# Score maxima in one pass over all eight heads: key staging, byte masks and the loop bookkeeping of `score_maxima`

A Trainium2 kernel in raw Bass, reviewed for correctness before it was run.

## The reference

~~~python
import numpy as np
import jax
import jax.numpy as jnp
def _softmax(x, axis=-1):
    return jax.nn.softmax(x, axis=axis)
def _gelu(x):
    return jax.nn.gelu(x, approximate=True)
def _silu(x):
    return jax.nn.silu(x)
def _sigmoid(x):
    return jax.nn.sigmoid(x)
def _layernorm(x, axis=-1, eps=1e-05):
    m = jnp.mean(x, axis=axis, keepdims=True)
    v = jnp.var(x, axis=axis, keepdims=True)
    return (x - m) / jnp.sqrt(v + eps)
def _scatter_add(tgt, idx, src, axis=0):
    return tgt.at[idx].add(src)
def _segment_sum(src, seg, n):
    return jax.ops.segment_sum(src, seg, n)
kernel_name = 'mk_gnn_resnorm_d4_gnn_r32_ae50f5'
def setup_inputs(seed: int=0):
    np.random.seed(seed)
    _w = jnp.asarray
    def _rec_inputs():
        import jax
        import jax.numpy as jnp
        _gk = jax.random.key(seed)
        x = -0.000202 + 1 * jax.random.normal(jax.random.fold_in(_gk, 1), (3125, 128), jnp.float32)
        src = jax.random.randint(jax.random.fold_in(_gk, 2), (100000,), 0, 3125, jnp.int32)
        dst = jnp.minimum((3125 * jax.random.uniform(jax.random.fold_in(_gk, 3), (100000,)) ** 2.0).astype(jnp.int32), 99999)
        _o = jnp.argsort(dst, stable=True)
        src = src[_o]
        dst = dst[_o]
        edge_type_500 = jax.random.randint(jax.random.fold_in(_gk, 14), (100000,), 0, 500, jnp.int32)
        return (x, src, dst, edge_type_500)
    x, src, dst, edge_type_500 = _rec_inputs()
    def _L0_gnn_setup():
        import jax, jax.numpy as jnp
        import numpy as np
        N_NODES = 50000
        N_EDGES = 18750
        N_RELS = 500
        D = 128
        key = jax.random.key(seed)
        ks = jax.random.split(key, 8)
        h = jax.random.normal(ks[0], (N_NODES, D), dtype=jnp.float32)
        norm = jax.random.uniform(ks[1], (N_NODES, 1), dtype=jnp.float32)
        rel_emb = jax.random.normal(ks[2], (N_RELS, D), dtype=jnp.float32)
        lim = np.sqrt(6.0 / (D + D)) * np.sqrt(2.0)
        W_neighbor = jax.random.uniform(ks[3], (D, D), dtype=jnp.float32, minval=-lim, maxval=lim)
        loop_weight = jax.random.uniform(ks[4], (D, D), dtype=jnp.float32, minval=-lim, maxval=lim)
        edge_src = jax.random.randint(ks[5], (N_EDGES,), 0, N_NODES, dtype=jnp.int64 if jax.config.jax_enable_x64 else jnp.int32)
        edge_dst = jax.random.randint(ks[6], (N_EDGES,), 0, N_NODES, dtype=edge_src.dtype)
        edge_type = jax.random.randint(ks[7], (N_EDGES,), 0, N_RELS, dtype=edge_src.dtype)
        return {'h': h, 'norm': norm, 'rel_emb': rel_emb, 'W_neighbor': W_neighbor, 'loop_weight': loop_weight, 'edge_src': edge_src, 'edge_dst': edge_dst, 'edge_type': edge_type}
    _L0_gnn_all = _L0_gnn_setup()
    _L0_gnn_in = {k: v for k, v in _L0_gnn_all.items() if k in ('rel_emb', 'W_neighbor', 'loop_weight')}
    del _L0_gnn_all
    def _L1_gnn_setup():
        import jax, jax.numpy as jnp
        import numpy as np
        N = 50000
        E = 25000
        F = 128
        UNITS = 128
        ATT_UNITS = 128
        HEADS = 8
        def segment_softmax(scores, seg, num_segments):
            smax = jax.ops.segment_max(scores, seg, num_segments=num_segments)
            sexp = jnp.exp(scores - smax[seg])
            ssum = jax.ops.segment_sum(sexp, seg, num_segments=num_segments)
            return sexp / ssum[seg]
        key = jax.random.key(seed)
        ks = jax.random.split(key, 6)
        s = 1.0 / np.sqrt(F).astype(np.float32)
        return {'x': jax.random.normal(ks[0], (N, F), dtype=jnp.float32), 'edge_index': jax.random.randint(ks[1], (2, E), 0, N, dtype=jnp.int32), 'query_kernel': jax.random.normal(ks[2], (F, ATT_UNITS), dtype=jnp.float32) * s, 'query_bias': jnp.zeros((ATT_UNITS,), jnp.float32), 'key_kernel': jax.random.normal(ks[3], (F, ATT_UNITS), dtype=jnp.float32) * s, 'key_bias': jnp.zeros((ATT_UNITS,), jnp.float32), 'kernel': jax.random.normal(ks[4], (F, UNITS), dtype=jnp.float32) * s, 'bias': jnp.zeros((UNITS,), jnp.float32)}
    _L1_gnn_all = _L1_gnn_setup()
    _L1_gnn_in = {k: v for k, v in _L1_gnn_all.items() if k in ('query_kernel', 'query_bias', 'key_kernel', 'key_bias', 'kernel', 'bias')}
    del _L1_gnn_all
    def _L2_gnn_setup():
        import jax, jax.numpy as jnp
        import numpy as np
        N_NODES = 3125
        N_EDGES = 50000
        D_IN = 128
        D_OUT = 128
        key = jax.random.key(seed)
        k1, k2, k3, k4 = jax.random.split(key, 4)
        feat = jax.random.normal(k1, (N_NODES, D_IN), dtype=jnp.float32)
        weight = jax.random.normal(k2, (D_IN, D_OUT), dtype=jnp.float32) * (1.0 / np.sqrt(D_IN))
        src = jax.random.randint(k3, (N_EDGES,), 0, N_NODES, dtype=jnp.int64)
        dst = jax.random.randint(k4, (N_EDGES,), 0, N_NODES, dtype=jnp.int64)
        return {'feat': feat, 'weight': weight, 'src': src, 'dst': dst}
    _L2_gnn_all = _L2_gnn_setup()
    _L2_gnn_in = {k: v for k, v in _L2_gnn_all.items() if k in ('weight',)}
    del _L2_gnn_all
    def _L3_gnn_setup():
        import jax, jax.numpy as jnp
        import numpy as np
        N_NODES = 50000
        def _gcn_norm(edge_index, num_nodes):
            loop = jnp.arange(num_nodes, dtype=edge_index.dtype)
            src = jnp.concatenate([edge_index[0], loop])
            dst = jnp.concatenate([edge_index[1], loop])
            deg = jax.ops.segment_sum(jnp.ones_like(dst, dtype=jnp.float32), dst, num_segments=num_nodes)
            dinv = jnp.where(deg > 0, jax.lax.rsqrt(deg), 0.0)
            norm = dinv[src] * dinv[dst]
            return (src, dst, norm)
        def _gcn_layer(x, W, b, src, dst, norm, num_nodes):
            h = x @ W
            msg = h[src] * norm[:, None]
            agg = jax.ops.segment_sum(msg, dst, num_segments=num_nodes)
            return agg + b
        key = jax.random.key(seed)
        ks = jax.random.split(key, 5)
        N, E, F, H, O = (N_NODES, 25000, 128, 128, 128)
        x = jax.random.normal(ks[0], (N, F), dtype=jnp.float32)
        edge_index = jax.random.randint(ks[1], (2, E), 0, N, dtype=jnp.int64)
        W1 = jax.random.normal(ks[2], (F, H), dtype=jnp.float32) * (1.0 / np.sqrt(F))
        b1 = jnp.zeros((H,), dtype=jnp.float32)
        W2 = jax.random.normal(ks[3], (H, O), dtype=jnp.float32) * (1.0 / np.sqrt(H))
        b2 = jnp.zeros((O,), dtype=jnp.float32)
        return {'x': x, 'edge_index': edge_index, 'W1': W1, 'b1': b1, 'W2': W2, 'b2': b2}
    _L3_gnn_all = _L3_gnn_setup()
    _L3_gnn_in = {k: v for k, v in _L3_gnn_all.items() if k in ('W1', 'b1', 'W2', 'b2')}
    del _L3_gnn_all
    return {'x': x, 'src': src, 'dst': dst, 'edge_type_500': edge_type_500, 'L0_gnn_rel_emb': _L0_gnn_in['rel_emb'], 'L0_gnn_W_neighbor': _L0_gnn_in['W_neighbor'], 'L0_gnn_loop_weight': _L0_gnn_in['loop_weight'], 'L1_gnn_query_kernel': _L1_gnn_in['query_kernel'], 'L1_gnn_query_bias': _L1_gnn_in['query_bias'], 'L1_gnn_key_kernel': _L1_gnn_in['key_kernel'], 'L1_gnn_key_bias': _L1_gnn_in['key_bias'], 'L1_gnn_kernel': _L1_gnn_in['kernel'], 'L1_gnn_bias': _L1_gnn_in['bias'], 'L2_gnn_weight': _L2_gnn_in['weight'], 'L3_gnn_W1': _L3_gnn_in['W1'], 'L3_gnn_b1': _L3_gnn_in['b1'], 'L3_gnn_W2': _L3_gnn_in['W2'], 'L3_gnn_b2': _L3_gnn_in['b2']}
def reference(x, src, dst, edge_type_500, L0_gnn_rel_emb, L0_gnn_W_neighbor, L0_gnn_loop_weight, L1_gnn_query_kernel, L1_gnn_query_bias, L1_gnn_key_kernel, L1_gnn_key_bias, L1_gnn_kernel, L1_gnn_bias, L2_gnn_weight, L3_gnn_W1, L3_gnn_b1, L3_gnn_W2, L3_gnn_b2):
    import jax
    import jax.numpy as jnp
    def _L0_gnn_ref(h, norm, rel_emb, W_neighbor, loop_weight, edge_src, edge_dst, edge_type):
        import jax, jax.numpy as jnp
        import numpy as np
        N_NODES = 50000
        N_EDGES = 18750
        N_RELS = 500
        D = 128
        loop_message = h @ loop_weight
        relation = rel_emb[edge_type]
        node = h[edge_src]
        msg = (node + relation) @ W_neighbor
        agg = jax.ops.segment_sum(msg, edge_dst, num_segments=h.shape[0])
        node_repr = agg * norm
        node_repr = jax.nn.relu(node_repr + loop_message)
        return node_repr
    def _L1_gnn_ref(x, edge_index, query_kernel, query_bias, key_kernel, key_bias, kernel, bias):
        import jax, jax.numpy as jnp
        import numpy as np
        N = 50000
        E = 25000
        F = 128
        UNITS = 128
        ATT_UNITS = 128
        HEADS = 8
        def segment_softmax(scores, seg, num_segments):
            smax = jax.ops.segment_max(scores, seg, num_segments=num_segments)
            sexp = jnp.exp(scores - smax[seg])
            ssum = jax.ops.segment_sum(sexp, seg, num_segments=num_segments)
            return sexp / ssum[seg]
        num_nodes = x.shape[0]
        loop = jnp.arange(num_nodes, dtype=edge_index.dtype)
        row = jnp.concatenate([edge_index[0], loop])
        col = jnp.concatenate([edge_index[1], loop])
        Q = jax.nn.relu(x @ query_kernel + query_bias)[row]
        K = jax.nn.relu(x @ key_kernel + key_bias)[col]
        V = (x @ kernel)[col]
        Qh = Q.reshape(-1, HEADS, ATT_UNITS // HEADS)
        Kh = K.reshape(-1, HEADS, ATT_UNITS // HEADS)
        att = jnp.sum(Qh * Kh, axis=-1)
        alpha = segment_softmax(att, row, num_nodes)
        Vh = V.reshape(-1, HEADS, UNITS // HEADS)
        msg = Vh * alpha[:, :, None]
        out = jax.ops.segment_sum(msg, row, num_segments=num_nodes)
        out = out.reshape(num_nodes, UNITS)
        out = out + bias
        return out
    def _L2_gnn_ref(feat, weight, src, dst):
        import jax, jax.numpy as jnp
        import numpy as np
        N_NODES = 3125
        N_EDGES = 50000
        D_IN = 128
        D_OUT = 128
        n = feat.shape[0]
        ones = jnp.ones(src.shape[0], dtype=feat.dtype)
        out_deg = jnp.clip(jax.ops.segment_sum(ones, src, num_segments=n), 1.0)
        feat_src = feat * (out_deg ** (-0.5))[:, None]
        agg = jax.ops.segment_sum(feat_src[src], dst, num_segments=n)
        rst = agg @ weight
        in_deg = jnp.clip(jax.ops.segment_sum(ones, dst, num_segments=n), 1.0)
        rst = rst * (in_deg ** (-0.5))[:, None]
        return rst
    def _L3_gnn_ref(x, edge_index, W1, b1, W2, b2):
        import jax, jax.numpy as jnp
        import numpy as np
        N_NODES = 50000
        def _gcn_norm(edge_index, num_nodes):
            loop = jnp.arange(num_nodes, dtype=edge_index.dtype)
            src = jnp.concatenate([edge_index[0], loop])
            dst = jnp.concatenate([edge_index[1], loop])
            deg = jax.ops.segment_sum(jnp.ones_like(dst, dtype=jnp.float32), dst, num_segments=num_nodes)
            dinv = jnp.where(deg > 0, jax.lax.rsqrt(deg), 0.0)
            norm = dinv[src] * dinv[dst]
            return (src, dst, norm)
        def _gcn_layer(x, W, b, src, dst, norm, num_nodes):
            h = x @ W
            msg = h[src] * norm[:, None]
            agg = jax.ops.segment_sum(msg, dst, num_segments=num_nodes)
            return agg + b
        N = x.shape[0]
        src, dst, norm = _gcn_norm(edge_index, N)
        x = jax.nn.relu(_gcn_layer(x, W1, b1, src, dst, norm, N))
        x = _gcn_layer(x, W2, b2, src, dst, norm, N)
        return x
    edge_index = jnp.stack([src, dst])
    deg = jnp.maximum(jax.ops.segment_sum(jnp.ones(dst.shape, jnp.float32), dst, num_segments=3125), 1.0)
    deg_isqrt = deg ** (-0.5)
    x = _layernorm(x + _L0_gnn_ref(x, deg_isqrt[:, None], L0_gnn_rel_emb, L0_gnn_W_neighbor, L0_gnn_loop_weight, src, dst, edge_type_500), axis=-1)
    x = _layernorm(x + _L1_gnn_ref(x, edge_index, L1_gnn_query_kernel, L1_gnn_query_bias, L1_gnn_key_kernel, L1_gnn_key_bias, L1_gnn_kernel, L1_gnn_bias), axis=-1)
    x = _layernorm(x + _L2_gnn_ref(x, L2_gnn_weight, src, dst), axis=-1)
    x = _layernorm(x + _L3_gnn_ref(x, edge_index, L3_gnn_W1, L3_gnn_b1, L3_gnn_W2, L3_gnn_b2), axis=-1)
    return x
_drawn_inputs = setup_inputs
def setup_inputs(seed=0):
    import zlib
    import numpy as np
    out = dict(_drawn_inputs(seed))
    spreads = {'L1_gnn_query_bias': (0.0, 0.1),
     'L1_gnn_key_bias': (0.0, 0.304),
     'L1_gnn_bias': (0.0, 0.1),
     'L3_gnn_b1': (0.0, 0.1),
     'L3_gnn_b2': (0.0, 0.1)}
    factors = {}
    for name, (base, spread) in spreads.items():
        noise = np.random.default_rng([zlib.crc32(name.encode()), seed]).standard_normal(out[name].shape)
        drawn = base * np.exp(spread * noise) if base else spread * noise
        out[name] = jnp.asarray(drawn.astype(out[name].dtype))
    for name, factor in factors.items():
        out[name] = (out[name] * factor).astype(out[name].dtype)
    return out
~~~

## The kernel before

This version passed the check below.

Parts that the change does not touch are left out, as marked.

~~~python
import concourse.bass as bass
from concourse import mybir
from contextlib import ExitStack
F32, BF16, F16, I32 = mybir.dt.float32, mybir.dt.bfloat16, mybir.dt.float16, mybir.dt.int32
ALU = mybir.AluOpType
ACT = mybir.ActivationFunctionType
AX = mybir.AxisListType
ds = bass.ds
N = 3125
E = 100000
D = 128
P = 128
NREL = 500
SB = -(-N // P)
TB = -(-NREL // P)
CW = 448
NC = -(-N // CW)
NP = NC * CW
EPS = 1e-5
RB = 112
RPC = CW // RB
NRB = NP // RB
W = 12
ND = SB * P
TG = 112
NG = 7
NT = TG * NG
TF = E // P
TR = E - TF * P
T = 4
NU = NT // T
NH = 3
G = 3
WG = 32
NTG = -(-E // (P * G))
QJ = 9
QP = NTG * G // QJ
EDGE = 32
BB = 12
BG = BB * T // G
NBODY = NTG // BG
HOT = T * (WG * (SB + TB) + 2 * P)
NZ = sum(len({(T * r + u) % G for r in range(h, NH * G, NH)} & {0}) for h in range(NH) for u in range(T))
# ... lines 44 to 62 left out
def allocate(nc, ctx):
    m = Mem()
    sb = lambda name, shape, dt: ctx.enter_context(nc.sbuf_tensor(name, shape, dt))
# ... lines 66 to 68 left out
    m.passed = ctx.enter_context(nc.semaphore("passed"))
    m.minus_half = sb("minus_half", [P, NRB], F32)
    m.ps = ctx.enter_context(nc.psum_tensor("ps", [P, 8, 512], F32))
    m.bank = [m.ps[:, i, :] for i in range(8)]
    return m
def edge_tables(nc, m, src, dst, typ, base_d, ends_d, t):
    with ExitStack() as ctx:
        sb = lambda name, shape, dt: ctx.enter_context(nc.sbuf_tensor(name, shape, dt))
        flat = m.at[:, :, :].rearrange("p b d -> p (b d)")[0:TG, :].bitcast(F32)
        size, at = NG * P, [0]
        def carve(k, dt):
            at[0] += k * size
            return flat[:, at[0] - k * size:at[0]].bitcast(dt).rearrange("p (k g e) -> p k g e", k=k, e=P)
# ... lines 82 to 100 left out
        loaded = ctx.enter_context(nc.semaphore("edges_loaded"))
        based = ctx.enter_context(nc.semaphore("bases_stored"))
        baseb = ctx.enter_context(nc.semaphore("bases_back"))
        ready = ctx.enter_context(nc.semaphore("tables_ready"))
        mnready = ctx.enter_context(nc.semaphore("mins_ready"))
        idr = ctx.enter_context(nc.semaphore("ident_ready"))
        turned = ctx.enter_context(nc.semaphore("tables_turned"))
        freed = ctx.enter_context(nc.semaphore("banks_freed"))
        dstep = ctx.enter_context(nc.semaphore("dve_step"))
        judged = ctx.enter_context(nc.semaphore("order_judged"))
        zeroed = ctx.enter_context(nc.semaphore("pool_step"))
# ... lines 112 to 223 left out
        def _(pe):
# ... lines 225 to 235 left out
            pe.wait_ge(judged, 1)
            nc.tensor.transpose(m.bank[7][0:1, 0:QP], worst[:, 0:1], m.ident[0:QP, 0:QP]).then_inc(turned, 1)
def count_edges(nc, m, t):
    with ExitStack() as ctx:
        sb = lambda name, shape, dt: ctx.enter_context(nc.sbuf_tensor(name, shape, dt))
# ... lines 241 to 245 left out
        cleared, col_ready, mm_done, evac, bank_free, any_keys, any_hot, any_used, any_copied = \
            (ctx.enter_context(nc.semaphore(n)) for n in names)
        block = ctx.enter_context(nc.Block())
        NW = -(-N // W)
        SA = 512 // WG
# ... lines 251 to 254 left out
        def _(v):
# ... lines 256 to 307 left out
            with v.Else():
                FAR = 10000.0
# ... lines 310 to 407 left out
def column_sums(nc, m, t, rel, aggr_d, deg_d):
    with ExitStack() as ctx:
        sb = lambda name, shape, dt: ctx.enter_context(nc.sbuf_tensor(name, shape, dt))
# ... lines 411 to 415 left out
        sem = lambda name: ctx.enter_context(nc.semaphore(name))
# ... lines 417 to 423 left out
        def _(sp):
# ... lines 425 to 428 left out
            deg = deg_d.rearrange("(a n) -> a n", a=1)
            sp.dma_start(deg[:, NP:ND], tail[:, :]).then_inc(turned, 16)
            sp.wait_ge(turned, 16)
            for c in range(NC):
# ... lines 433 to 435 left out
            with nc.allow_non_contiguous_dma(reason="one short vector"):
                sp.dma_start(m.in_norm[:, :], deg_d[0:NP].rearrange("(b p) -> p b", p=RB)).then_inc(turned, 16)
            for c in range(NC):
                sp.wait_ge(copied, c + 1)
# ... lines 440 to 516 left out
SG = 5
NSG = SB // SG
def graph_conv(nc, m, tag, x, scale, weight, post, out, residual=None, bias=None, loop_weight=None, aggr_d=None,
               relu=False, norm=True, loops=0, out_degree=False):
    with ExitStack() as ctx:
        sb = lambda name, shape, dt: ctx.enter_context(nc.sbuf_tensor(f"{tag}_{name}", shape, dt))
# ... lines 523 to 538 left out
        sem = lambda name, used=True: ctx.enter_context(nc.semaphore(f"{tag}_{name}")) if used else None
# ... lines 540 to 579 left out
        def _(pe):
# ... lines 581 to 583 left out
            def chunk(c, first):
# ... lines 585 to 593 left out
                if loop_weight is not None:
# ... lines 595 to 600 left out
                    for j in range(RPC):
                        nc.tensor.matmul(bank_loop[0:RB, j * D:(j + 1) * D], xt[:, j * RB:(j + 1) * RB], wl[:, :],
                                         start=True, stop=True)
                pe.wait_ge(aggt_ready, c + 1)
                pe.wait_ge(finished, 1 + c)
                for j in range(RPC):
                    last = nc.tensor.matmul(bank_rows[0:RB, j * D:(j + 1) * D], aggt[:, j * RB:(j + 1) * RB],
                                            w[:, :], start=True, stop=True)
                last.then_inc(mixed, 1)
# ... lines 610 to 613 left out
        def _(act):
            def count(b, before):
                act.wait_ge(counted, before + 1)
                nc.scalar.activation(junk[:, :], m.at[:, ds(b, 1), 0:NP].rearrange("p a n -> p (a n)"), ACT.Copy,
                                     accum_out=m.out_norm[:, ds(b, 1)]).then_inc(counted, 1)
            def body(c):
                if aggr_d is None:
                    act.wait_ge(summed, c + 1)
                    act.wait_ge(mixed, 1 + c)
                    nc.scalar.activation(aggt[:, :], bank_agg[:, 0:CW], ACT.Copy).then_inc(aggt_ready, 1)
                if loop_weight is not None:
                    act.wait_ge(turned, c + 1)
                    act.wait_ge(mixed, 1 + c)
                    nc.scalar.activation(xt[:, :], bank_t[:, 0:CW], ACT.Copy).then_inc(xt_ready, 1)
                if out_degree and not isinstance(c, int):
                    for i in range(4):
                        count(4 * c + i, 4 * c + i + 1)
# ... lines 631 to 643 left out
        def _(v):
            v.sem_inc(finished, 1)
            v.sem_inc(rows_used, 1)
            flat = [RB, RPC, D]
            if loops:
                for b in range(SB):
                    a = m.at[:, b, b * P:(b + 1) * P]
                    v.tensor_tensor(a, a, m.identb[:, :], op=ALU.add if loops > 0 else ALU.subtract)\
                     .then_inc(looped, 1)
            s = Steps(v, step)
            for g in range(NSG):
                xg = xs[g % 2][:, :, :]
                v.wait_ge(xs_loaded[g % 2], 16 * (g // 2 + 1))
                if scale is not None:
                    s.link(v.tensor_tensor(xg, xg, scale[:, g * SG:(g + 1) * SG].unsqueeze(2)
                                           .to_broadcast([P, SG, D]), op=ALU.mult))
# ... lines 660 to 662 left out
            def body(c, s):
                if aggr_d is not None:
                    v.wait_ge(summed, c + 1)
                    v.wait_ge(rows_loaded, 16 * nl * (c + 1))
# ... lines 667 to 669 left out
                rows = bank_rows[0:RB, :].rearrange("p (j f) -> p j f", f=D)
                s.link(v.tensor_tensor(y[:, :, :], rows, post[:, ds(c * RPC, RPC)].unsqueeze(2).to_broadcast(flat),
                                       op=ALU.mult))
                if bias is not None:
                    s.link(v.tensor_tensor(y[:, :, :], y[:, :, :], bb[:, :].unsqueeze(1).to_broadcast(flat),
                                           op=ALU.add))
                if loop_weight is not None:
                    s.link(v.tensor_tensor(y[:, :, :], y[:, :, :],
                                           bank_loop[0:RB, :].rearrange("p (j f) -> p j f", f=D), op=ALU.add))
                if relu:
                    s.link(v.tensor_single_scalar(y[:, :, :], y[:, :, :], 0.0, op=ALU.max))
                if residual is not None:
                    v.wait_ge(rows_loaded, 16 * nl * (c + 1))
                    s.link(v.tensor_tensor(y[:, :, :], y[:, :, :], xr[:, :, :], op=ALU.add))
# ... lines 684 to 686 left out
                if norm:
                    layer_norm(v, s, m, y, o, st, mv, sd, normed, rooted, c).then_inc(finished, 1)
                else:
                    v.tensor_copy(o[:, :, :], y[:, :, :]).then_inc(finished, 1)
                return s.n
            v.wait_ge(w_loaded, 16 * nw)
            n = 1 + (bias is not None) + (loop_weight is not None) + relu + (residual is not None) + \
                (RPC + 1 if norm else 0)
            with v.Fori(0, NC) as c:
                s = Steps(v, step, n * c + n0)
                assert body(c, s) == n
HEADS = 8
HD = D // HEADS
NX = 6
KS = NX * HD
KM = KS + 3
Q_PIECES = (0, 1, 0, 1, 2, 0)
K_PIECES = (0, 0, 1, 1, 0, 2)
VW = 32
DG = 5
NDG = SB // DG
NS = 3
PARTS = ((0, 1536), (1536, NP))
NE = 8
LAG = 3
def turn_and_project(nc, m, ad, deg_d, x1, wq, bq, wk, bk, wv, qs, ks, vd):
    with ExitStack() as ctx:
        sb = lambda name, shape, dt: ctx.enter_context(nc.sbuf_tensor("prj_" + name, shape, dt))
# ... lines 715 to 719 left out
        pieces = [sb(f"pieces{k}", [P, 3, CW], BF16) for k in range(2)]
        vals = sb("vals", [RB, RPC, HEADS, VW], F32)
        onesb = sb("onesb", [P, (KM - KS) * HEADS * ND // P], BF16)
        zeros = sb("zeros", [P, HEADS, ND - NP], BF16)
        zerov = sb("zerov", [ND - NP, HEADS * VW], F32)
        TPC = 4
        rows = [m.spare[:, i * ND:(i + 1) * ND] for i in range(TPC)]
        sem = lambda name: ctx.enter_context(nc.semaphore("prj_" + name))
        (w_loaded, rows_loaded, x_turned, xt_ready, made, relued, step, split, valued, stored, filled,
# ... lines 729 to 744 left out
        def _(sp):
# ... lines 746 to 753 left out
            with nc.allow_non_contiguous_dma(reason="one short vector"):
                sp.dma_start(m.loop_norm[:, :], deg_d[0:NP].rearrange("(b p) -> p b", p=RB))\
                  .then_inc(degrees_loaded, 16)
                sp.dma_start(m.loop_norm_s[:, :], deg_d.rearrange("(b p) -> p b", p=P)).then_inc(degrees_loaded, 16)
            sp.wait_ge(filled, 1)
            sp.dma_start(ks[KS:KM, :, :].rearrange("r h n -> (r h n)").rearrange("(p f) -> p f", p=P), onesb[:, :])\
              .then_inc(padded, 16)
            for a in (qs, ks):
                sp.dma_start(a[0:KS, :, NP:ND], zeros[0:KS, :, :]).then_inc(padded, 16)
            sp.dma_start(vd[NP:ND, :], zerov[:, :]).then_inc(padded, 16)
            def store_turned(c, t):
                i = TPC * c + t
                for h in range(2):
                    hold(sp, evac[h], 1 + 2 * (i + 1), m.passed)
                sp.dma_start(ad[ds(i * P, P), :], rows[t][:, 0:NP]).then_inc(turned_stored[t // 2], 16)
            def body(c):
                if not isinstance(c, int):
                    hold(sp, x_turned, c + 1, m.passed)
                    sp.dma_start(xr[:, :, :], chunk_rows(x1, c + 1)).then_inc(rows_loaded, 16)
                store_turned(c, 0)
                hold(sp, split, 1 + 2 * (c + 1), m.passed)
                for k, (pcs, a) in enumerate(((Q_PIECES, qs), (K_PIECES, ks))):
                    for g in range(NX):
                        sp.dma_start(a[g * HD:(g + 1) * HD, :, ds(c * CW, CW)].rearrange("r h n -> h r n"),
                                     pieces[k][:, pcs[g], :]).then_inc(stored, 16)
                if not isinstance(c, int):
                    store_turned(c, 1)
                hold(sp, valued, 1 + c + 1, m.passed)
                sp.dma_start(vd[ds(c * CW, CW), :].rearrange("(j p) f -> p j f", p=RB),
                             vals[:, :, :, :].rearrange("p j h w -> p j (h w)")).then_inc(stored, 16)
                if not isinstance(c, int):
                    store_turned(c, 2)
                    hold(sp, turned_stored[0], 32 * (c + 1), m.passed)
# ... lines 787 to 789 left out
                sp.sem_inc(out_free, 1)
                if not isinstance(c, int):
                    hold(sp, turned_stored[1], 32 * (c + 1), m.passed)
                    sp.sem_inc(rows_free[1], 1)
            over_chunks(sp, body)
            sp.wait_ge(turned_stored[0], 32 * (NC - 1) + 16)
            sp.wait_ge(padded, 16 * 4)
        @block.tensor
        def _(pe):
            pe.sem_inc(made, 1)
            pe.wait_ge(looped, SB)
            def turn(c, t):
                i = TPC * c + t
                for g, (lo, hi) in enumerate(groups):
                    pe.wait_ge(evac[g % 2], 2 * i + 1 + g // 2)
                    for b in range(lo, hi):
                        bank = m.bank[4 + 2 * (g % 2) + (b - lo) // 4]
                        last = nc.tensor.matmul(bank[:, (b - lo) % 4 * P:((b - lo) % 4 + 1) * P],
                                                m.at[:, b, ds(i * P, P)], m.identb[:, :], start=True, stop=True)
                    last.then_inc(turned, 1)
            def body(c):
                pe.wait_ge(rows_loaded, 16 * (c + 1))
                pe.wait_ge(xt_ready, c + 1)
                for j in range(RPC):
                    last = nc.tensor.transpose(bank_x[:, j * RB:(j + 1) * RB], xr[:, j, :], m.ident[0:RB, 0:RB])
                last.then_inc(x_turned, 1)
                turn(c, 0)
                pe.wait_ge(xt_ready, c + 2)
                for k in range(2):
                    pe.wait_ge(relued, 1 + 2 * c)
                    nc.tensor.matmul(bank_qk[k][:, 0:CW], w[:, k, :], xt[:, :], start=True, stop=True)\
                      .then_inc(made, 1)
                if not isinstance(c, int):
                    turn(c, 1)
                pe.wait_ge(valued, 1 + c)
                for j in range(RPC):
                    last = nc.tensor.matmul(bank_v[0:RB, j * D:(j + 1) * D], xt[:, j * RB:(j + 1) * RB],
                                            w[:, 2, :], start=True, stop=True)
                last.then_inc(made, 1)
                if not isinstance(c, int):
                    turn(c, 2)
                    turn(c, 3)
            pe.wait_ge(w_loaded, 80)
            over_chunks(pe, body)
        def copy_groups(wait, copy, engine, c, t, done):
            i = TPC * c + t
            wait(rows_free[t // 2], c + 1)
            for g in (engine, engine + 2):
# ... lines 838 to 840 left out
                if hi - lo == 8:
                    copy(rows[t][:, lo * P:hi * P].rearrange("p (k n) -> p k n", n=512),
                         m.ps[:, first:first + 2, :]).then_inc(done, 1)
                else:
                    copy(rows[t][:, lo * P:hi * P], m.ps[:, first, 0:(hi - lo) * P]).then_inc(done, 1)
        @block.scalar
        def _(act):
# ... lines 848 to 853 left out
            def body(c):
# ... lines 855 to 859 left out
                for k in range(2):
                    act.wait_ge(made, 1 + 3 * c + k + 1)
                    nc.scalar.activation(qk[k][:, :], bank_qk[k][:, 0:CW], ACT.Relu, bias=b2[:, k:k + 1])\
                      .then_inc(relued, 1)
                if not isinstance(c, int):
                    for t in range(1, TPC):
                        copy_out(c, t)
# ... lines 867 to 871 left out
                pool.tensor_tensor(norm[:, :], norm[:, :], m.minus_half[0:norm.shape[0], 0:norm.shape[1]], op=ALU.pow)
        @block.vector
        def _(v):
            v.sem_inc(valued, 1)
            v.sem_inc(split, 1)
            v.sem_inc(evac[1], 1)
            for b in range(SB):
                a = m.at[:, b, b * P:(b + 1) * P]
                v.tensor_tensor(a, a, m.identb[:, :], op=ALU.add).then_inc(looped, 1)
            v.tensor_single_scalar(m.out_norm[:, :], m.out_norm[:, :], 1.0, op=ALU.max).then_inc(clipped, 1)
            v.memset(zeros[:, :, :], 0.0)
            v.memset(zerov[:, :], 0.0)
            v.memset(onesb[:, :], 1.0).then_inc(filled, 1)
            v.memset(vals[:, :, :, HD + 1:VW], 0.0)
            v.memset(vals[:, :, :, HD:HD + 1], 1.0).then_inc(filled, 1)
            v.wait_ge(filled, 2)
            def copy_out(c, t):
                copy_groups(v.wait_ge, v.tensor_copy, 1, c, t, evac[1])
            def body(c):
                s = Steps(v, step, 6 * c)
                copy_out(c, 0)
                v.wait_ge(out_free, c + 1)
                for k in range(2):
                    v.wait_ge(relued, 1 + 2 * c + k + 1)
                    s.link(v.tensor_copy(pieces[k][:, 0, :], qk[k][:, :]))
                    s.link(v.tensor_tensor(qk[k][:, :], qk[k][:, :], pieces[k][:, 0, :], op=ALU.subtract))
                    s.link(v.tensor_copy(pieces[k][:, 1, :], qk[k][:, :]))
                    v.tensor_tensor(pieces[k][:, 2, :], qk[k][:, :], pieces[k][:, 1, :], op=ALU.subtract)\
                     .then_inc(split, 1)
                if not isinstance(c, int):
                    copy_out(c, 1)
                v.wait_ge(made, 1 + 3 * c + 3)
                v.tensor_copy(vals[:, :, :, 0:HD],
                              bank_v[0:RB, :].rearrange("p (j h f) -> p j h f", j=RPC, h=HEADS))\
                 .then_inc(valued, 1)
                if not isinstance(c, int):
                    copy_out(c, 2)
                    copy_out(c, 3)
            over_chunks(v, body)
            v.wait_ge(degrees_loaded, 32)
            v.tensor_single_scalar(m.loop_norm[:, :], m.loop_norm[:, :], 1.0, op=ALU.add).then_inc(clipped, 1)
            v.tensor_single_scalar(m.loop_norm_s[:, :], m.loop_norm_s[:, :], 1.0, op=ALU.add).then_inc(clipped, 1)
def score_maxima(nc, m, qs, ks):
    with ExitStack() as ctx:
        sb = lambda name, shape, dt: ctx.enter_context(nc.sbuf_tensor("max_" + name, shape, dt))
        HH = HEADS // 2
        mall = sb("mall", [P, SB, HEADS], F32)
        with ExitStack() as c2:
            sb2 = lambda name, shape, dt: c2.enter_context(nc.sbuf_tensor("max_" + name, shape, dt))
            kk = m.spare[0:KS, 0:HH * NP].rearrange("p (h n) -> p h n", h=HH)
            q = [sb2(f"q{i}", [KS, HH, P], BF16) for i in range(2)]
            mask = [sb2(f"mask{i}", [P, NP], BF16) for i in range(2)]
            flat = m.ps[:, :, :].rearrange("p k n -> p (k n)")
            mx = [sb2(f"mx{i}", [P, HH, len(PARTS)], F32) for i in range(2)]
            names = "keys_loaded q_used scored maxed masked stepped".split()
            sems = {n: c2.enter_context(nc.semaphore("max_" + n)) for n in names}
            keys_loaded, q_used, scored, maxed, masked, stepped = (sems[n] for n in names)
            block = c2.enter_context(nc.Block())
            q_loaded = [c2.enter_context(nc.semaphore(f"max_q_loaded{i}")) for i in range(2)]
            NPT = len(PARTS)
            per = NPT * HH
            @block.sync
            def _(sp):
                for hh in range(2):
                    at = hh * SB
                    if hh:
                        sp.wait_ge(q_used, SB + 1)
                    sp.dma_start(kk[:, :, :], ks[0:KS, hh * HH:(hh + 1) * HH, 0:NP]).then_inc(keys_loaded, 16)
                    def load(b, slot, used):
                        if used is not None:
                            hold(sp, q_used, used + 1, m.passed)
                        sp.dma_start(q[slot][:, :, :], qs[0:KS, hh * HH:(hh + 1) * HH, ds(b * P, P)])\
                          .then_inc(q_loaded[slot], 16)
                    load(0, at % 2, None if hh == 0 else at - 1)
                    with sp.Fori(0, SB // 2) as i:
                        load(2 * i + 1, (at + 1) % 2, at + 2 * i)
                        load(2 * i + 2, at % 2, at + 2 * i + 1)
            @block.tensor
            def _(pe):
                for hh in range(2):
                    at = hh * SB
                    def scores(b, slot, uses):
                        r = at + b
                        pe.wait_ge(q_loaded[slot], 16 * uses)
                        for h in range(HH):
                            for part, (lo, hi) in enumerate(PARTS):
                                pe.wait_ge(maxed, per * r + NPT * h + part + 1)
                                for col in range(lo, hi, 512):
                                    n = min(512, hi - col)
                                    last = nc.tensor.matmul(flat[:, col:col + n], q[slot][:, h, :], kk[:, h, col:col + n],
                                                            start=True, stop=True)
                                last.then_inc(scored, 1)
                    pe.wait_ge(keys_loaded, 16 * (hh + 1))
                    scores(0, at % 2, at // 2 + 1)
                    with pe.Fori(0, SB // 2) as i:
                        scores(2 * i + 1, (at + 1) % 2, (at + 1) // 2 + 1 + i)
                        scores(2 * i + 2, at % 2, (at + 2) // 2 + 1 + i)
            @block.scalar
            def _(act):
                def make(b, r):
                    if not (isinstance(r, int) and r < 2):
                        act.wait_ge(q_used, r)
                    return m.at[:, ds(b, 1), 0:NP].rearrange("p a n -> p (a n)")
                for hh in range(2):
                    at = hh * SB
                    nc.scalar.activation(mask[at % 2][:, :], make(0, at), ACT.Sign).then_inc(masked, 1)
                    with act.Fori(0, SB // 2) as i:
                        for z in (1, 2):
                            nc.scalar.activation(mask[(at + z) % 2][:, :], make(2 * i + z, at + 2 * i + z),
                                                 ACT.Sign).then_inc(masked, 1)
            @block.vector
            def _(v):
                v.sem_inc(q_used, 1)
                v.memset(mx[0][:, :, :], 0.0).then_inc(maxed, NPT)
                v.wait_ge(maxed, NPT)
                def head(r, h, slot):
                    for part, (lo, hi) in enumerate(PARTS):
                        hold(v, scored, per * r + NPT * h + part + 1, m.passed)
                        v.tensor_tensor_reduce(
                            out=flat[:, lo:hi], in0=flat[:, lo:hi], in1=mask[slot][:, lo:hi],
                            scale=1.0, scalar=0.0, op0=ALU.mult, op1=ALU.max,
                            accum_out=mx[slot][:, h, part:part + 1]).then_inc(maxed, 1)
                def finish(b, r, hh, slot):
                    v.wait_ge(maxed, per * (r + 1) + NPT)
                    v.tensor_reduce(mall[:, ds(b, 1), hh * HH:(hh + 1) * HH].rearrange("p a h -> p (a h)"),
                                    mx[slot][:, :, :], axis=AX.X, op=ALU.max).then_inc(q_used, 1)
                for hh in range(2):
                    at = hh * SB
                    def body(b, r, slot, before):
                        hold(v, masked, r + 1, m.passed)
                        head(r, 0, slot)
                        if before is not None:
                            finish(before, r - 1, hh, 1 - slot)
                        for h in range(1, HH):
                            head(r, h, slot)
                    body(0, at, at % 2, None)
                    with v.Fori(0, SB // 2) as i:
                        body(2 * i + 1, at + 2 * i + 1, (at + 1) % 2, 2 * i)
                        body(2 * i + 2, at + 2 * i + 2, at % 2, 2 * i + 1)
                    finish(SB - 1, at + SB - 1, hh, at % 2)
        with ExitStack() as c2:
            sb2 = lambda name, shape, dt: c2.enter_context(nc.sbuf_tensor("neg_" + name, shape, dt))
            pcs = sb2("pieces", [P, SB, 3, HEADS], BF16)
            rows = sb2("rows", [3 * HEADS, ND], BF16)
            step = c2.enter_context(nc.semaphore("neg_step"))
            turned = c2.enter_context(nc.semaphore("neg_turned"))
            rowed = c2.enter_context(nc.semaphore("neg_rowed"))
            stored = c2.enter_context(nc.semaphore("neg_stored"))
            block = c2.enter_context(nc.Block())
            @block.vector
            def _(v):
                s = Steps(v, step)
                s.link(v.tensor_single_scalar(mall[:, :, :], mall[:, :, :], -1.0, op=ALU.mult))
                split3(v, s, [pcs[:, :, k, :] for k in range(3)], mall[:, :, :])
                v.wait_ge(turned, 1)
                v.tensor_copy(rows[:, 0:6 * 512].rearrange("p (k n) -> p k n", n=512), m.ps[0:3 * HEADS, 0:6, :])
                v.tensor_copy(rows[:, 6 * 512:ND], m.ps[0:3 * HEADS, 6, 0:P]).then_inc(rowed, 1)
            @block.tensor
            def _(pe):
                pe.wait_ge(step, 5)
                for b in range(SB):
                    last = nc.tensor.matmul(m.bank[b // 4][0:3 * HEADS, (b % 4) * P:(b % 4 + 1) * P],
                                            pcs[:, b, :, :], m.identb[:, :], start=True, stop=True)
                last.then_inc(turned, 1)
            @block.sync
            def _(sp):
                sp.wait_ge(rowed, 1)
                for k in range(3):
                    sp.dma_start(qs[KS + k, :, :], rows[k * HEADS:(k + 1) * HEADS, :]).then_inc(stored, 16)
                sp.wait_ge(stored, 48)
def attend(nc, m, x1, qs, ks, vd, ad, bias, out):
    with ExitStack() as ctx:
        sb = lambda name, shape, dt: ctx.enter_context(nc.sbuf_tensor("att_" + name, shape, dt))
        k = [sb(f"k{i}", [KM, HEADS, P], BF16) for i in range(DG)]
        vv = [sb(f"v{i}", [P, HEADS, VW], F32) for i in range(DG)]
        a = [sb(f"a{i}", [P, CW], BF16) for i in range(DG)]
        NQ = NE // 2
        more = sb("e", [P, 4, CW], F32)
        quad = [m.spare[:, i * 8 * CW:(i + 1) * 8 * CW].bitcast(F32).rearrange("p (z n) -> p z n", z=4)
                for i in range(NQ - 1)] + [more[:, :, :]]
        e = [quad[i // 2][:, 2 * (i % 2):2 * (i % 2) + 2, :] for i in range(NE)]
        q = sb("q", [KM, HEADS, CW], BF16)
        bb = m.spare[0:RB, TB * ND - 2 * D:].bitcast(F32)
        acc_y = sb("acc", [P, 2 * CW], F32)
        acc = acc_y[:, :].rearrange("p (z n) -> p z n", z=2)
        y = acc_y[0:RB, 0:RPC * D].rearrange("p (j f) -> p j f", f=D)
        xr = sb("xr", [RB, RPC, D], F32)
        o = y
        rden = sb("rden", [RB, 2, RPC, HEADS // 2], F32)
        st = sb("st", [RB, RPC, 6], F32)
        mv = sb("mv", [RB, RPC, 2], F32)
# ... lines 1063 to 1065 left out
        sems = {n: ctx.enter_context(nc.semaphore("att_" + n)) for n in names}
        (b_loaded, x_loaded, scored, exped, weighed, summed, acc_ready, turned, step,
         normed, rooted, finished, stored, out_free, turned_used) = (sems[n] for n in names)
        q_loaded = [ctx.enter_context(nc.semaphore(f"att_q{i}")) for i in range(2)]
        slot_loaded = [ctx.enter_context(nc.semaphore(f"att_slot{i}")) for i in range(DG)]
        block = ctx.enter_context(nc.Block())
        HP = HEADS // 2
        PB = SB * HP
        S0 = DG * HP // 2
        @block.sync
        def _(sp):
            def load_queries(c, part):
                heads = slice(0, 2) if part == 0 else slice(2, HEADS)
                sp.dma_start(q[:, heads, :], qs[:, heads, ds(c * CW, CW)]).then_inc(q_loaded[part], 16)
            def load_slot(c, g, i):
                hold(sp, summed, HP // 2 * ((c * NDG + g) * DG + i + 1), m.passed)
                row = (g * DG + i) * P
                sp.dma_start(k[i][:, :, :], ks[:, :, ds(row, P)]).then_inc(slot_loaded[i], 16)
                sp.dma_start(a[i][:, :], ad[ds(row, P), ds(c * CW, CW)]).then_inc(slot_loaded[i], 16)
                sp.dma_start(vv[i][:, :, :], vd[ds(row, P), :].rearrange("p (h w) -> p h w", w=VW))\
# ... lines 1086 to 1120 left out
        def _(pool):
            with pool.Fori(0, NC) as c:
                inverse_roots(pool, m, mv, sd, normed, rooted, c)
        @block.tensor
        def _(pe):
            def scores(n, i, h):
                if n >= NS:
                    pe.wait_ge(exped, n - NS + 1)
                for z in range(2):
                    last = nc.tensor.matmul(m.bank[2 * (n % NS) + z][:, 0:CW], k[i][:, 2 * h + z, :],
                                            q[:, 2 * h + z, :], start=True, stop=True)
                last.then_inc(scored, 1)
            def sums(c, d, start, stop):
                pe.wait_ge(weighed, 2 * SB * c + d + 1)
                for z in range(4):
                    head = 4 * (d % 2) + z
                    last = nc.tensor.matmul(m.bank[2 * NS + d % 2][VW * z:VW * (z + 1), 0:CW],
                                            vv[d // 2 % DG][:, head, :], quad[(2 * SB * c + d) % NQ][:, z, :],
                                            start=start, stop=stop)
                last.then_inc(summed, 1)
            def turn_sums(c):
                pe.wait_ge(acc_ready, c + 1)
                for z in range(2):
                    for j in range(RPC):
                        last = nc.tensor.transpose(m.bank[2 * NS + z][0:RB, j * P:(j + 1) * P],
                                                   acc[:, z, j * RB:(j + 1) * RB], m.ident[:, :])
                last.then_inc(turned, 1)
# ... lines 1148 to 1180 left out
        def _(v):
# ... lines 1182 to 1200 left out
            def rows(c):
# ... lines 1202 to 1208 left out
                for z in range(2):
                    s.done(v.tensor_tensor(y[:, :, z * half:(z + 1) * half].rearrange("p j (h f) -> p j h f", f=HD),
                                           sums[z][:, :, :, 0:HD],
                                           rden[:, z, :, :].unsqueeze(3).to_broadcast([RB, RPC, HEADS // 2, HD]),
                                           op=ALU.mult))
                v.wait_ge(x_loaded, 16 * (c + 1))
# ... lines 1215 to 1233 left out
def pad_input(nc, m, x, x_pad, states):
    with ExitStack() as ctx:
        zeros = ctx.enter_context(nc.sbuf_tensor("pad_zeros", [ND - N, D], F32))
        zeroed = ctx.enter_context(nc.semaphore("pad_zeroed"))
        stored = ctx.enter_context(nc.semaphore("pad_stored"))
# ... lines 1239 to 1243 left out
        def _(sp):
# ... lines 1245 to 1247 left out
            for a in states:
                sp.dma_start(a[NP:ND, :], zeros[0:ND - NP, :]).then_inc(stored, 16)
            sp.wait_ge(stored, 16 * (2 + len(states)))
def build_program(nc, x, src, dst, edge_type_500, L0_gnn_rel_emb, L0_gnn_W_neighbor, L0_gnn_loop_weight,
                  L1_gnn_query_kernel, L1_gnn_query_bias, L1_gnn_key_kernel, L1_gnn_key_bias, L1_gnn_kernel,
                  L1_gnn_bias, L2_gnn_weight, L3_gnn_W1, L3_gnn_b1, L3_gnn_W2, L3_gnn_b2, out):
    def dram(name, shape, dt):
        return nc.dram_tensor(name, shape, dt, kind="Internal").ap()
    x0, x1, x2, x3, x4 = (dram(f"state{i}", [ND, D], F32) for i in range(5))
    base_d, ends_d = dram("base_d", [NT], I32), dram("ends_d", [2, NT], F32)
    deg_d, aggr_d = dram("deg_d", [ND], F32), dram("aggr_d", [P, NP], F32)
    qs, ks = (dram(n, [KM, HEADS, ND], BF16) for n in ("queries", "keys"))
    vd, ad = dram("values", [ND, HEADS * VW], F32), dram("counts_turned", [ND, NP], BF16)
    with ExitStack() as ctx:
        sb = lambda name, shape, dt: ctx.enter_context(nc.sbuf_tensor(name, shape, dt))
# ... lines 1263 to 1265 left out
        m.at, t_rt = m.counts[:, 0:SB, :], m.counts[:, SB:SB + TB, :]
        m.spare = t_rt.rearrange("p b d -> p (b d)")
        pad_input(nc, m, x, x0, (x1, x2, x3, x4))
        with ExitStack() as tctx:
            t = Mem()
            tb = lambda name, shape, dt: tctx.enter_context(nc.sbuf_tensor(name, shape, dt))
# ... lines 1272 to 1277 left out
            t.key += [t.rows[:, k, :] for k in range(2)]
            t.spare = tb("spare", [P, HOT], BF16)
            t.far = t.spare[:, 0:4 * NT].bitcast(F32)
            t.key += [t.far[:, 0:NT], t.far[:, NT:NT + NT // 2].bitcast(F16), t.far[:, NT + NT // 2:2 * NT].bitcast(F16)]
            with ExitStack() as ectx:
# ... lines 1283 to 1288 left out
        m.out_norm = sb("out_norm", [P, SB], F32)
        graph_conv(nc, m, "L0", x0, None, L0_gnn_W_neighbor, m.in_norm, x1, residual=x0,
                   loop_weight=L0_gnn_loop_weight, aggr_d=aggr_d, relu=True, out_degree=True)
        turn_and_project(nc, m, ad, deg_d, x1, L1_gnn_query_kernel, L1_gnn_query_bias, L1_gnn_key_kernel,
                         L1_gnn_key_bias, L1_gnn_kernel, qs, ks, vd)
        score_maxima(nc, m, qs, ks)
        attend(nc, m, x1, qs, ks, vd, ad, L1_gnn_bias, x2)
        graph_conv(nc, m, "L2", x2, m.out_norm, L2_gnn_weight, m.in_norm, x3, residual=x2, loops=-1)
        graph_conv(nc, m, "L3a", x3, m.loop_norm_s, L3_gnn_W1, m.loop_norm, x4, bias=L3_gnn_b1, relu=True,
                   norm=False, loops=1)
        graph_conv(nc, m, "L3b", x4, m.loop_norm_s, L3_gnn_W2, m.loop_norm, out, residual=x3, bias=L3_gnn_b2)
_NAMES = ["x", "src", "dst", "edge_type_500", "L0_gnn_rel_emb", "L0_gnn_W_neighbor", "L0_gnn_loop_weight",
          "L1_gnn_query_kernel", "L1_gnn_query_bias", "L1_gnn_key_kernel", "L1_gnn_key_bias", "L1_gnn_kernel",
          "L1_gnn_bias", "L2_gnn_weight", "L3_gnn_W1", "L3_gnn_b1", "L3_gnn_W2", "L3_gnn_b2"]
def kernel(**inputs):
# ... lines 1304 to 1309 left out
    for name in _NAMES:
        a = np.ascontiguousarray(inputs[name])
        arrays[f"in_{name}"] = a
        args.append(nc.dram_tensor(f"in_{name}", a.shape, mybir.dt.from_np(a.dtype), kind="ExternalInput").ap())
    args.append(nc.dram_tensor("out", (N, D), F32, kind="ExternalOutput").ap())
# ... lines 1315 to 1318 left out
~~~

## The change

The pass that finds each node's largest masked attention score ran twice, once for each half of the heads, and rebuilt the neighbour masks each time. This version sets `HH = HEADS` and makes one pass. Four heads' keys sit in `m.spare` and four in a new buffer, and the masks shrink to one byte per entry to help pay for the space. Keys load head by head behind the first query tile, so the tensor engine can start on head 0 before the remaining keys arrive.

~~~diff
--- before.py
+++ after.py
@@ -913,15 +913,16 @@
             v.tensor_single_scalar(m.loop_norm_s[:, :], m.loop_norm_s[:, :], 1.0, op=ALU.add).then_inc(clipped, 1)
 def score_maxima(nc, m, qs, ks):
     with ExitStack() as ctx:
         sb = lambda name, shape, dt: ctx.enter_context(nc.sbuf_tensor("max_" + name, shape, dt))
-        HH = HEADS // 2
+        HH = HEADS
         mall = sb("mall", [P, SB, HEADS], F32)
         with ExitStack() as c2:
             sb2 = lambda name, shape, dt: c2.enter_context(nc.sbuf_tensor("max_" + name, shape, dt))
-            kk = m.spare[0:KS, 0:HH * NP].rearrange("p (h n) -> p h n", h=HH)
+            more = sb2("keys", [KS, HH // 2, NP], BF16)
+            kk = [m.spare[0:KS, h * NP:(h + 1) * NP] for h in range(HH // 2)] + [more[:, h, :] for h in range(HH // 2)]
             q = [sb2(f"q{i}", [KS, HH, P], BF16) for i in range(2)]
-            mask = [sb2(f"mask{i}", [P, NP], BF16) for i in range(2)]
+            mask = [sb2(f"mask{i}", [P, NP], mybir.dt.uint8) for i in range(2)]
             flat = m.ps[:, :, :].rearrange("p k n -> p (k n)")
             mx = [sb2(f"mx{i}", [P, HH, len(PARTS)], F32) for i in range(2)]
             names = "keys_loaded q_used scored maxed masked stepped".split()
             sems = {n: c2.enter_context(nc.semaphore("max_" + n)) for n in names}
@@ -931,38 +932,38 @@
             NPT = len(PARTS)
             per = NPT * HH
             @block.sync
             def _(sp):
-                for hh in range(2):
+                for hh in range(1):
                     at = hh * SB
-                    if hh:
-                        sp.wait_ge(q_used, SB + 1)
-                    sp.dma_start(kk[:, :, :], ks[0:KS, hh * HH:(hh + 1) * HH, 0:NP]).then_inc(keys_loaded, 16)
                     def load(b, slot, used):
                         if used is not None:
                             hold(sp, q_used, used + 1, m.passed)
                         sp.dma_start(q[slot][:, :, :], qs[0:KS, hh * HH:(hh + 1) * HH, ds(b * P, P)])\
                           .then_inc(q_loaded[slot], 16)
-                    load(0, at % 2, None if hh == 0 else at - 1)
+                    load(0, 0, None)
+                    for h in range(HH):
+                        sp.dma_start(kk[h], ks[0:KS, h, 0:NP]).then_inc(keys_loaded, 16)
                     with sp.Fori(0, SB // 2) as i:
                         load(2 * i + 1, (at + 1) % 2, at + 2 * i)
                         load(2 * i + 2, at % 2, at + 2 * i + 1)
             @block.tensor
             def _(pe):
-                for hh in range(2):
+                for hh in range(1):
                     at = hh * SB
                     def scores(b, slot, uses):
                         r = at + b
                         pe.wait_ge(q_loaded[slot], 16 * uses)
                         for h in range(HH):
+                            if isinstance(b, int):
+                                pe.wait_ge(keys_loaded, 16 * (h + 1))
                             for part, (lo, hi) in enumerate(PARTS):
                                 pe.wait_ge(maxed, per * r + NPT * h + part + 1)
                                 for col in range(lo, hi, 512):
                                     n = min(512, hi - col)
-                                    last = nc.tensor.matmul(flat[:, col:col + n], q[slot][:, h, :], kk[:, h, col:col + n],
+                                    last = nc.tensor.matmul(flat[:, col:col + n], q[slot][:, h, :], kk[h][:, col:col + n],
                                                             start=True, stop=True)
                                 last.then_inc(scored, 1)
-                    pe.wait_ge(keys_loaded, 16 * (hh + 1))
                     scores(0, at % 2, at // 2 + 1)
                     with pe.Fori(0, SB // 2) as i:
                         scores(2 * i + 1, (at + 1) % 2, (at + 1) // 2 + 1 + i)
                         scores(2 * i + 2, at % 2, (at + 2) // 2 + 1 + i)
@@ -971,9 +972,9 @@
                 def make(b, r):
                     if not (isinstance(r, int) and r < 2):
                         act.wait_ge(q_used, r)
                     return m.at[:, ds(b, 1), 0:NP].rearrange("p a n -> p (a n)")
-                for hh in range(2):
+                for hh in range(1):
                     at = hh * SB
                     nc.scalar.activation(mask[at % 2][:, :], make(0, at), ACT.Sign).then_inc(masked, 1)
                     with act.Fori(0, SB // 2) as i:
                         for z in (1, 2):
@@ -994,9 +995,9 @@
                 def finish(b, r, hh, slot):
                     v.wait_ge(maxed, per * (r + 1) + NPT)
                     v.tensor_reduce(mall[:, ds(b, 1), hh * HH:(hh + 1) * HH].rearrange("p a h -> p (a h)"),
                                     mx[slot][:, :, :], axis=AX.X, op=ALU.max).then_inc(q_used, 1)
-                for hh in range(2):
+                for hh in range(1):
                     at = hh * SB
                     def body(b, r, slot, before):
                         hold(v, masked, r + 1, m.passed)
                         head(r, 0, slot)
~~~

## The check

The check is the build for the chip, then a run in the instruction-level simulator with its race detector on. The run must end, and the outputs must be finite and agree with the reference within bounds. The ways it can end:

A. it passes
B. a data race: two accesses to the same memory (SBUF, PSUM or DRAM) that nothing orders, a PSUM bank conflict among them
C. a semaphore race: a wait that different increments can meet, or an increment or clear that is not ordered with a wait and can change what the wait sees
D. deadlock or hang: instructions wait on each other for ever, whether the build finds the cycle, the simulator stops, or the run times out
E. NaN or inf turns up in an output or on the way
F. wrong values: finite, but they differ from the reference by more than the check allows
G. a read of memory that was never written or still holds another tile's data, or an access out of bounds
H. the build refuses the kernel: no space, an operand or instruction that the hardware rules do not allow, or a check of the builder such as low-precision accumulation
I. the chip stops the program with an error

## The review, before the run

**SBUF space.** `more` takes 4·3136·2 = 25088 B per partition. The two `q` tiles take 4096, the byte masks 6272, `mx` 128 and `mall` 800, about 36.4 KB together. `attend`, live at the same nesting depth and unchanged, takes about 40.0 KB: k 10240, v 5120, a 4480, `more` 7168, q 7168, acc 3584, xr 2048 and small ones. That version built, so this one fits. The `m.spare` half uses 4·3136 = 12544 of 12800 elements.

**Shapes.** `kk[h]` is [96, 3136] in both halves and matches `ks[0:KS, h, 0:NP]`. `finish` reduces [P, 8, 2] into the eight columns of `mall`. Safe.

**PSUM.** Part 0 is banks 0–2 and part 1 is banks 3–6. Before (r, h, part) PE waits for `per * r + NPT * h + part + 1`. With the initial `NPT` that is the count after DVE finished the same part of the preceding head. With per = 16 the final count is 2 + 16·25 = 402. Safe.

**Query slots.** `load(2i+1)` needs `q_used` ≥ 2i+1, so tiles 0..2i−1 are finished. `load(2i+2)` needs 2i+2, so tile 2i is finished. Each `q_loaded[slot]` has one DMA in flight. PE waits for 16·(1+i) on slot 1 and 16·(2+i) on slot 0, which match. No cycle: tile b+1 needs only the finishes through b−1.

**Masks.** ACT waits for `q_used` ≥ r before writing the slot last read at r−2. Counts are non-negative, so Sign gives 0 or 1, exact in uint8. DVE converts inputs to fp32. The remaining doubt is whether the builder accepts uint8 beside an fp32 PSUM operand in `tensor_tensor_reduce`.

**Numerics.** Scores are products of relu outputs, so masking to 0 and taking the maximum from 0 is unchanged.

**Keys: the least trusted place.** SP issues eight DMAs back to back, all with `.then_inc(keys_loaded, 16)`, and waits for nothing between them. During tile 0 PE runs `pe.wait_ge(keys_loaded, 16 * (h + 1))` for h = 0..7.

Only the last value, 128, requires all eight transfers. At h = 0 the wait needs 16, and up to 128 increments are outstanding. The DMA for head 1 can supply part of those 16 while `kk[0]` is still landing. The same holds at 32, 48 and so on to 112.

The Trainium skill's "DMA: Bandwidth & Descriptors" page says that a transfer's engines finish independently, that completion is not FIFO per issuing engine, and that two in-flight DMAs on one semaphore can pass a partial threshold early. One SP queue therefore does not rescue the pattern.

The old code had one key DMA per half, and the second was issued only after `sp.wait_ge(q_used, SB + 1)`, so every threshold had one meaning. Elsewhere the file keeps overlapping transfers apart: `turned_stored[t // 2]`, `q_loaded[part]` and `slot_loaded[i]` are separate semaphores, while `w_loaded` and `padded` are waited for at their full totals.

No other line orders head h's transfer before its matmul. `q_loaded[0]` covers only the query tile. The matmuls behind these waits also read possibly unwritten key bytes, but the ambiguous wait comes first. One semaphore per head, or one wait for 128 before tile 0, would close it.

**Later tiles.** The Fori bodies skip the key waits because `b` is not an int. PE has by then passed 128, so the keys are complete. Safe.

**Chances.** A 18%, B 9%, C 59%, D 2%, E 1%, F 2%, G 2%, H 6%, I 1%.

Forecast: C.

## The result

The version failed with a semaphore race.

~~~text
SemaphoreRace: PE (I-5079) waits for semaphore $175 max_keys_loaded >= 16, which can be met by SP (I-5040) (incremented it to 16) and also by SP (I-5047) (incremented it to 128): on hardware the wait may pass after either.
~~~

## The repair

A later version passed the same check. Against the failing version:

~~~diff
--- before.py
+++ after.py
@@ -918,50 +918,52 @@
         mall = sb("mall", [P, SB, HEADS], F32)
         with ExitStack() as c2:
             sb2 = lambda name, shape, dt: c2.enter_context(nc.sbuf_tensor("max_" + name, shape, dt))
             more = sb2("keys", [KS, HH // 2, NP], BF16)
             kk = [m.spare[0:KS, h * NP:(h + 1) * NP] for h in range(HH // 2)] + [more[:, h, :] for h in range(HH // 2)]
             q = [sb2(f"q{i}", [KS, HH, P], BF16) for i in range(2)]
             mask = [sb2(f"mask{i}", [P, NP], mybir.dt.uint8) for i in range(2)]
             flat = m.ps[:, :, :].rearrange("p k n -> p (k n)")
             mx = [sb2(f"mx{i}", [P, HH, len(PARTS)], F32) for i in range(2)]
-            names = "keys_loaded q_used scored maxed masked stepped".split()
+            names = "q_used scored maxed masked stepped".split()
             sems = {n: c2.enter_context(nc.semaphore("max_" + n)) for n in names}
-            keys_loaded, q_used, scored, maxed, masked, stepped = (sems[n] for n in names)
+            q_used, scored, maxed, masked, stepped = (sems[n] for n in names)
             block = c2.enter_context(nc.Block())
             q_loaded = [c2.enter_context(nc.semaphore(f"max_q_loaded{i}")) for i in range(2)]
+            head_loaded = [c2.enter_context(nc.semaphore(f"max_head_loaded{h}")) for h in range(3)]
             NPT = len(PARTS)
             per = NPT * HH
             @block.sync
             def _(sp):
                 for hh in range(1):
                     at = hh * SB
                     def load(b, slot, used):
                         if used is not None:
                             hold(sp, q_used, used + 1, m.passed)
                         sp.dma_start(q[slot][:, :, :], qs[0:KS, hh * HH:(hh + 1) * HH, ds(b * P, P)])\
                           .then_inc(q_loaded[slot], 16)
                     load(0, 0, None)
                     for h in range(HH):
-                        sp.dma_start(kk[h], ks[0:KS, h, 0:NP]).then_inc(keys_loaded, 16)
+                        sp.dma_start(kk[h], ks[0:KS, h, 0:NP]).then_inc(head_loaded[(h + 3) // 4], 16)
                     with sp.Fori(0, SB // 2) as i:
                         load(2 * i + 1, (at + 1) % 2, at + 2 * i)
                         load(2 * i + 2, at % 2, at + 2 * i + 1)
             @block.tensor
             def _(pe):
                 for hh in range(1):
                     at = hh * SB
                     def scores(b, slot, uses):
                         r = at + b
                         pe.wait_ge(q_loaded[slot], 16 * uses)
                         for h in range(HH):
                             if isinstance(b, int):
-                                pe.wait_ge(keys_loaded, 16 * (h + 1))
+                                if h in (0, 1, 5):
+                                    pe.wait_ge(head_loaded[(h + 3) // 4], (16, 64, 48)[(h + 3) // 4])
                             for part, (lo, hi) in enumerate(PARTS):
                                 pe.wait_ge(maxed, per * r + NPT * h + part + 1)
                                 for col in range(lo, hi, 512):
                                     n = min(512, hi - col)
                                     last = nc.tensor.matmul(flat[:, col:col + n], q[slot][:, h, :], kk[h][:, col:col + n],
                                                             start=True, stop=True)
                                 last.then_inc(scored, 1)
                     scores(0, at % 2, at // 2 + 1)
                     with pe.Fori(0, SB // 2) as i:
~~~

## Why

The fault is one semaphore counted through eight transfers that overlap. SP runs the loop `for h in range(HH):` around `sp.dma_start(kk[h], ks[0:KS, h, 0:NP]).then_inc(keys_loaded, 16)`. With `HH = HEADS` that makes eight DMAs, issued with no wait between them. PE, in tile 0, reads the count as a queue position: `pe.wait_ge(keys_loaded, 16 * (h + 1))`.

The thresholds are 16, 32, up to 128. A threshold says which transfers have landed only if the transfers complete in issue order, or if it is the full total. Nothing gives the issue order. SP waits for no key transfer before issuing the next, and no progress of PE gates any of the eight.

The tool message fits this. It names the wait for `>= 16`, which belongs to h = 0, the only wait on this semaphore with that value. I-5040 "incremented it to 16" and is thus the first contributor. I-5047 "incremented it to 128", and 128 = 8·16, so it is the eighth. The two printed counts fit increments that arrived in issue order in the simulated run, yet by the message the eighth transfer could also have met the wait for 16. The wait therefore does not prove that `kk[0]` is loaded.

The version before had one key DMA per half. The second was issued only behind `sp.wait_ge(q_used, SB + 1)`, after the first half's tiles had been finished, so 16 and 32 each had one source.

The repair replaces `keys_loaded` with three semaphores and indexes them by `(h + 3) // 4`. Head 0 uses index 0, heads 1–4 use index 1, and heads 5–7 use index 2. The totals are 16·1 = 16, 16·4 = 64 and 16·3 = 48, exactly the tuple `(16, 64, 48)`. PE waits at `if h in (0, 1, 5):`, each time for a full total. No proper subset of a group's DMAs can reach its total, and no other group increments that semaphore.

Heads 2–4 follow the wait at h = 1 in PE's program order, and heads 6 and 7 follow the wait at h = 5. Every tile-0 matmul is thus behind a wait that covers its keys. The Fori tiles come later on PE, so they are covered too.

This cures the fault and does not merely silence the check. It still lets head 0 start early, and gives up per-head granularity within each group. Removing `keys_loaded` from `names` and from the unpacking is bookkeeping.

The repair leaves the single pass, the uint8 masks, the split key storage and `HH = HEADS` untouched, and the repaired version passed, so none of them was at fault.

Two other repairs, a semaphore per head and one wait for 128 before tile 0, follow from the same argument, but no run of either is shown. The tool printed only the wait at 16; that the waits at 32 to 112 share the ambiguity follows from the code. Whether the failing version's values would have been right in the simulator is not shown.

## On a chip

It could do harm: the Trainium skill's page "DMA: Bandwidth & Descriptors" says a DMA's engines finish independently, and reports stale partitions on trn2 when two in-flight DMAs shared a semaphore and a partial threshold passed early. Here some engines' increments for head 1 or later could fill the count of 16 while part of `kk[0]` had not landed, so tile 0's scores and maxima could be computed from old bytes. No chip run of this kernel is shown, and how far a wrong maximum would move the final output is not settled.

## The review in hindsight

The review forecast C and named the cause. The deciding step was to count what could be outstanding at the first wait: "At h = 0 the wait needs 16, and up to 128 increments are outstanding." It did not accept that a single SP queue orders completions, and it compared the old code, where the second key DMA stood behind a wait.

It also placed the semaphore ambiguity ahead of the resulting read of unlanded keys, which settled the letter. Its suspicion of uint8 beside a PSUM operand was closed by the repaired version, which keeps the byte masks and passes.

One small flaw: it offered `w_loaded` as an example of a wait at the full total, but the printed lines show waits such as `pe.wait_ge(w_loaded, 80)` and none of the increments. The argument did not depend on it.

## What to carry to other kernels

When one load is split into several DMAs so that compute can start early, list for each wait every DMA that may be in flight on that semaphore. A threshold below their total does not say which transfer has landed, even when all are issued from one queue, unless the later ones are issued only after their issuer knows that the counted ones have landed. Give each group that must be told apart its own semaphore and wait for that group's full total; then check, on each engine that reads the group, that every use comes after such a wait, and that no later DMA on the same semaphore is issued before its issuer knows that the group has landed.
